# A change to a kernel

A Trainium2 kernel in raw Bass. Each change is traced through the code before it is run; then its result is given, and at the end why.

## The inputs

From the reference program:

~~~python
kernel_name = 'mk_pixart_resid_d2_seqx_r8_7837e1'
~~~

The reference program's inputs, by name, type and shape:

~~~text
x: float32 [16, 128, 128]
cond_1024: float32 [16, 128]
ctx_1024: float32 [16, 77, 128]
L0_xcond_attn1_wq: float32 [128, 1024]
L0_xcond_attn1_wk: float32 [128, 1024]
L0_xcond_attn1_wv: float32 [128, 1024]
L0_xcond_attn1_wo: float32 [1024, 128]
L0_xcond_attn1_bo: float32 [128]
L0_xcond_attn2_wq: float32 [128, 1024]
L0_xcond_attn2_wk: float32 [128, 1024]
L0_xcond_attn2_wv: float32 [128, 1024]
L0_xcond_attn2_wo: float32 [1024, 128]
L0_xcond_attn2_bo: float32 [128]
L0_xcond_ff_w1: float32 [128, 1024]
L0_xcond_ff_b1: float32 [1024]
L0_xcond_ff_w2: float32 [512, 128]
L0_xcond_ff_b2: float32 [128]
L0_xcond_norm1_w: float32 [128, 256]
L0_xcond_norm1_b: float32 [256]
L0_xcond_norm2_w: float32 [128, 256]
L0_xcond_norm2_b: float32 [256]
L0_xcond_norm3_w: float32 [128, 256]
L0_xcond_norm3_b: float32 [256]
L0_ffn_sg: float32 [352, 128]
L0_ffn_su: float32 [352, 128]
L0_ffn_sd: float32 [128, 352]
L0_ffn_rg: float32 [7, 352, 128]
L0_ffn_ru: float32 [7, 352, 128]
L0_ffn_rd: float32 [7, 128, 352]
L0_ffn_wr: float32 [7, 128]
L0_ffn_rb: float32 [7]
L1_xcond_q_mu: float32 [1, 1, 128]
L1_xcond_q_logsig: float32 [1, 1, 128]
L1_xcond_lnkv_g: float32 [128]
L1_xcond_lnkv_b: float32 [128]
L1_xcond_lnq_g: float32 [128]
L1_xcond_lnq_b: float32 [128]
L1_xcond_lnm_g: float32 [128]
L1_xcond_lnm_b: float32 [128]
L1_xcond_lnp_g: float32 [128]
L1_xcond_lnp_b: float32 [128]
L1_xcond_wk: float32 [128, 128]
L1_xcond_bk: float32 [128]
L1_xcond_wv: float32 [128, 128]
L1_xcond_bv: float32 [128]
L1_xcond_wq: float32 [128, 128]
L1_xcond_bq: float32 [128]
L1_xcond_wu: float32 [128, 128]
L1_xcond_bu: float32 [128]
L1_xcond_w1: float32 [128, 128]
L1_xcond_b1: float32 [128]
L1_xcond_w2: float32 [128, 128]
L1_xcond_b2: float32 [128]
L1_ffn_w_gate: float32 [128, 8]
L1_ffn_b_gate: float32 [8]
L1_ffn_W1: float32 [8, 128, 512]
L1_ffn_b1: float32 [8, 512]
L1_ffn_W2: float32 [8, 512, 128]
L1_ffn_b2: float32 [8, 128]
~~~

## The kernel

This version passes the check below. Parts that the changes do not touch are left out, as marked.

~~~python
from contextlib import ExitStack
import concourse.bass as bass
from concourse import mybir
F32 = mybir.dt.float32
I32 = mybir.dt.int32
ALU = mybir.AluOpType
ACT = mybir.ActivationFunctionType
X = mybir.AxisListType.X
P = 128
B = 16
D = 128
C = 77
H = 16
DH = 64
INNER = H * DH
NCH = INNER // P
QH = 4
FF = 512
EPS = 1e-5
TOK = B * P
EA, IA = 7, 352
CA = -(-IA // P)
EB, FB = 8, 512
# ... lines 24 to 29 left out
ROW = D + 2
NSLOT = 4
N_STEPS = 12
SCORE_STEP = (0, 1, 2, 3, 4, 5, 6, 7)
SUM_STEP = (1, 2, 3, 4, 5, 6, 7, 8)
TURN_STEP = (2, 3, 4, 5, 7, 8, 9, 10)
EXP_RING = 3
G2_HEADS = (range(0, 3), range(3, 6), range(6, 8), range(8, 11), range(11, 14), range(14, 16))
FILL = [
    (("h2T", "v2_0"), ("g2_5",)),
    (("a2_0", "a2_1"), ("a2_2", "wo2", "rank")),
    (("q1_1",), ("k1_0",)),
    (("k1_1", "a2_3"), ("q1_0",)),
# ... lines 43 to 56 stand in the diff
PROJ_USES = [(n, STREAM[n], "dve" if n in ON_DVE else "act") for parts in FILL for part in parts for n in part]
NBANK = 3
FIRST_TILES = 2
# ... lines 60 to 63 left out
PAD_PARTS = 8
RANK_AT = [last + 3 for _, last in PARTS["a"][:-1]]
SLOT_STEPS = {
# ... lines 67 to 112 left out
def slot_steps(*names):
    found = [(4 * (it + 1) + g + phase, name, it, g) for its, kinds in SLOT_STEPS.items() for name in names if name in kinds
             for it in its for g, phase in zip(ROUTING_AT.get(name, range(4)), kinds[name])]
    return [step[1:] for step in sorted(found)]
# ... lines 117 to 123 stand in the diff
    if name[:2] == "v2":
        return i in V2_BLOCK
    if name == "hT":
        return i in range(len(X_GROUPS))
    if name == "rank":
        return i in RANK_AT
# ... lines 130 to 136 stand in the diff
        for name, _, eng in PROJ_USES:
            if not present(i, name):
# ... lines 139 to 142 left out
            plan[i, name] = (bank, full, done[eng], last[bank])
            last[bank] = (eng, done[eng])
# ... lines 145 to 150 stand in the diff
    return {steps[n]: (*found[n], places.index(n)) for n in places}.get
def last_of(i, *kinds, first=False):
    return [n for n, _, _ in PROJ_USES if n[:2] in kinds and present(i, n)][0 if first else -1]
def is_iteration(i, n):
    return isinstance(i, int) and i == n
def at(i, count):
    return count(i)
def from_one(eng, sem, count):
    if not isinstance(count, int) or count >= 1:
        eng.wait_ge(sem, count)
# ... lines 161 to 165 left out
def program(nc, A, row_names, out):
    PLAN = proj_plan()
    with ExitStack() as ctx:
# ... lines 169 to 171 left out
        def sb1(name, *shape, dt=F32):
            return phase1.enter_context(nc.sbuf_tensor("sb_" + name, list(shape), dt))
        def sem(name):
            return ctx.enter_context(nc.semaphore(name))
        eye = sb("eye", P, P)
# ... lines 177 to 182 left out
        cols = sb("cols", P, 24 + EB * FB // P)
# ... lines 184 to 201 left out
        sent_a, att_or_sent = (sb(n, P, B * ROW) for n in ("sent", "att_or_sent"))
# ... lines 203 to 211 left out
        h1T = sb1("h1T", P, B, P)
        ctxT = sb1("ctxT", P, B * C)
        cond_t = sb1("cond_t", P, B)
        nw = sb1("norm_w", P, 3, 2 * D)
        ada = sb1("ada", P, 3, 2, B)
        watt = sb1("watt", P, 2, 4, INNER)
        w1 = sb1("ff_w1", P, 2 * FF)
        w2 = sb1("ff_w2", P, FF // P, D)
# ... lines 220 to 239 stand in the diff
        phase1.close()
        w2b = sb("w2b", P, EB, FB // P, D)
        b1_cols = cols[:, 24:24 + EB * FB // P].rearrange("p (e c) -> p e c", e=EB)
        b2b = sb("b2b", P, EB, D)
        up_w = sb("up_w", P, NSLOT, 2 * CA * P)
        S = sb("S", P, B, D)
# ... lines 246 to 266 left out
        bex = sb("bex", 1, NR)
        lgmax, nmax, esum, rsum, rcol, nbias = (sb(n, P, B) for n in ("lgmax", "nmax", "esum", "rsum", "rcol", "nbias"))
# ... lines 269 to 281 stand in the diff
            R[name] = rows[:, at_col:at_col + n]
            at_col += n
        wks, wvs, wqTs, wus, w1s, w2s = (slot_w[:, n, :] for n in range(6))
        lnkv_g, lnkv_b, lnq_g, lnq_b, lnm_g, lnm_b, bk, bq, sb1_, bv = (cols[:, 14 + n:15 + n] for n in range(10))
        bank = [ctx.enter_context(nc.psum_tensor(f"bank{n}", [P, 512], F32)) for n in range(8)]
        proj = bank[0:NBANK]
        def quads(t):
            return t[:, :].rearrange("p (h n) -> p h n", h=QH)
        score = [quads(t) for t in bank[3:5]]
        trans = [quads(t) for t in bank[5:7]]
# ... lines 292 to 298 stand in the diff
        pre_T = sem("pre_T")
        pre_act = sem("pre_act")
        proj_full = sem("proj_full")
        emptied = {"act": sem("proj_act"), "dve": sem("proj_dve")}
        score_done, max_done, sub_done, exp_done = (
            sem(n) for n in ("score_done", "max_done", "sub_done", "exp_done"))
        row_sum_done, rden_done, norm_done, T_done, probT_ready, pv_done, o_kept = (
            sem(n) for n in ("row_sum_done", "rden_done", "norm_done", "T_done", "probT_ready", "pv_done", "o_kept"))
        gelu_done = sem("gelu_done")
        ln_step, ln_root = ({s: sem(n + s) for s in ("B", "CA")} for n in ("ln_step", "ln_root"))
# ... lines 309 to 312 left out
        v2_stored, v2_in = sem("v2_stored"), [sem(f"v2_in{n}") for n in range(2)]
# ... lines 314 to 326 left out
        sh_T_done, sh_T_ready, sh_up_done, sh_act_done, sh_h_ready, sh_y_done, sh_added = (
            sem("sh_" + n) for n in ("T_done", "T_ready", "up_done", "act_done", "h_ready", "y_done", "added"))
# ... lines 329 to 333 left out
        var_ready, root_ready = ({k: sem(f"sl_{n}_{k}") for k in "qmo"} for n in ("var_ready", "root_ready"))
        shift_ready, z_normed = ({k: sem(f"sl_{n}_{k}") for k in "qm"} for n in ("shift_ready", "z_normed"))
        zT_done, zT_ready = ({k: sem(f"sl_{n}_{k}") for k in "qm"} for n in ("zT_done", "zT_ready"))
# ... lines 337 to 349 left out
        def tiles(g):
            return range(4 * g, 4 * g + 4)
# ... lines 352 to 357 stand in the diff
        N_SMALL = 4
        NORM_STEPS = 4
# ... lines 360 to 364 left out
        def _(sp):
# ... lines 366 to 370 left out
            sp.dma_start(eye[:, :], A["eye"]).then_inc(ld_small, 16)
            sp.dma_start(cols[:, :], A["cols"]).then_inc(ld_small, 16)
# ... lines 373 to 386 stand in the diff
            sp.dma_start(down[:, :, :, :], A["down"]).then_inc(ld_moe, 16)
            sp.dma_start(tri[:, :], A["tri"]).then_inc(ld_moe, 16)
            sp.dma_start(tok_ids[:, :, :], A["tok_ids"]).then_inc(ld_slot, 16)
            sp.dma_start(wgate[:, :], A["wgate"]).then_inc(ld_slot, 16)
# ... lines 391 to 417 stand in the diff
                         A["cond"].rearrange("b d -> (b d)").partition_broadcast(P)).then_inc(ld_cond, 16)
            def place(x, m):
# ... lines 420 to 462 left out
        def _(pe):
# ... lines 464 to 480 left out
            def use(i, name):
                bank, _, _, free = PLAN[i, name]
                if free is not None:
                    pe.wait_ge(emptied[free[0]], at(i, lambda j: PLAN[j, name][3][1]))
                return proj[bank]
            def qk_proj(i, name, w, src, half, n):
# ... lines 487 to 490 left out
                mm.then_inc(proj_full, 1)
            def v_proj(i, name, w, src, half, n):
                t = use(i, name)
                pe.matmul(t[0:n, :], src, w[:, half * 512:(half + 1) * 512],
# ... lines 495 to 504 stand in the diff
                    pe.wait_ge(sub_done, at(i, lambda t: units_before(t) + u))
                for h in range(QH):
                    for r in range(2):
                        p = slice(DH * r, DH * r + DH)
# ... lines 509 to 512 left out
            def cross_score(i, u, j):
                if not (units_before(i) + u < 2):
                    pe.wait_ge(sub_done, at(i, lambda t: units_before(t) + u - 1))
                first = C * ((i - 1) % 2)
                pe.matmul(score[u % 2][:, :, 0:C], h2T[:, :], g2[:, QH * j:QH * (j + 1), first:first + C],
                          start=True, stop=True).then_inc(score_done, 1)
            def wait_context(i, j):
                made = [(t, f"g2_{n}") for n, some in enumerate(G2_HEADS) if set(some) & set(range(QH * j, QH * (j + 1)))
# ... lines 521 to 543 stand in the diff
                pe.wait_ge(emptied[eng], at(i, lambda j: PLAN[j - ago, name][2]))
            def fill(i, name):
                half = int(name[-1]) if name[-1] in "01" and "_" in name else 0
                if STREAM[name] == "N" and i == -1:
                    pe.wait_ge(pre_act, 1)
                if STREAM[name] == "N" and i + 1 in [first for first, _ in X_GROUPS]:
# ... lines 550 to 561 stand in the diff
                        emptied_by(i, "a2_3")
                    b, t = i - i % 2, use(i, name)
                    for n, h in enumerate(G2_HEADS[int(name[-1])]):
                        mm = pe.matmul(t[:, n * 2 * C:(n + 1) * 2 * C], a2[:, h, :], ctxT[:, b * C:(b + 2) * C],
# ... lines 566 to 591 stand in the diff
                    pe.wait_ge(pre_dve, x_normed(i))
                    for b in range(first, last):
                        mm = pe.transpose(t[:, (b - first) * P:(b - first + 1) * P], z_all[:, b, :], eye[:, :])
                    mm.then_inc(proj_full, 1)
# ... lines 596 to 608 left out
                if name == "ffout":
# ... lines 610 to 613 left out
                    mm.then_inc(proj_full, 1)
# ... lines 615 to 619 left out
                if name == "logit":
                    t = use(i, name)
                    emptied_by(i, "zT")
                    pe.matmul(t[:, 0:EA], zT[:, :], wr[:, :], start=True, stop=True).then_inc(proj_full, 1)
# ... lines 624 to 632 left out
            def iteration(i, S):
                scored, turned = units(S, SCORE_STEP), units(S, TURN_STEP)
                for k in range(N_STEPS):
                    if scored(k) and scored(k)[0] == "A" and scored(k)[1] % 2 == 0:
                        _, j, u = scored(k)
# ... lines 638 to 640 left out
                    if scored(k) and scored(k)[0] == "B":
                        _, j, u = scored(k)
                        if j == 0:
                            emptied_by(i, "h2T")
                        wait_context(i, j)
                        cross_score(i, u, j)
                    for name in FILL[k][0]:
# ... lines 648 to 665 stand in the diff
            turns(1, 5)
            pe.wait_ge(pre_act, 5)
            iteration(0, streams(0))
# ... lines 669 to 679 left out
            def sh_down(g):
                pe.wait_ge(sh_h_ready, CA * (g + 1))
# ... lines 682 to 710 left out
            def turn_rows(x, q, u):
                m, r = NSLOT * q + u + 2, (u + 2) % NSLOT
                if exists(m, NBLK[x]):
                    pe.wait_ge(blk_in[r], 16 * (q + 1 + (u + 2) // NSLOT + IN_BEFORE[x][r]))
                    pe.transpose(bank[0][:, 0:P], blk_x[:, r, 0:D], eye[:, :]).then_inc(xT_done[x], 1)
# ... lines 716 to 841 left out
        def _(act):
            def turned(first, last):
                for g in range(first, last):
                    act.wait_ge(pre_T, g + 1)
                    if g >= 1:
                        ins = act.activation(ctxT[:, 4 * (g - 1) * C:4 * g * C].rearrange("p (n c) -> p n c", n=4),
                                             trans[g % 2][:, :, 0:C], ACT.Copy)
                    else:
                        for b in range(FIRST_TILES):
                            ins = act.activation(h1T[:, b, :], trans[g % 2][:, b, :], ACT.Identity,
                                                 bias=ada[:, 0, 1, b:b + 1], scale=ada[:, 0, 0, b:b + 1])
                    ins.then_inc(pre_act, 1)
            act.wait_ge(pre_dve, PRE_ADA)
            turned(0, 1)
            def empty(i, name, dst, src=None, **kw):
                bank = PLAN[i, name][0]
                act.wait_ge(proj_full, at(i, lambda j: PLAN[j, name][1]))
                act.activation(dst, src(proj[bank]), kw.pop("f", ACT.Copy), **kw).then_inc(emptied["act"], 1)
# ... lines 860 to 863 left out
            def modulated(i, name, dst, norm, b):
                empty(i, name, dst[:, :], lambda t: t[:, 0:P], f=ACT.Identity,
                      bias=ada[:, norm, 1, bass.ds(b, 1)], scale=ada[:, norm, 0, bass.ds(b, 1)])
            def fill(i, name):
                half = int(name[-1]) if "_" in name else 0
# ... lines 869 to 874 stand in the diff
                          lambda t: t[:, 0:len(some) * 2 * C].rearrange("p (c n) -> p c n", n=2 * C))
                if name[:2] in ("q1", "k1"):
                    empty(i, name, {"q1": q1T, "k1": k1T}[name[:2]][:, wide, :], lambda t: chunks(t, P))
                if name[:2] == "v1":
                    empty(i, name, v1[:, head8, :], lambda t: heads(t, P))
# ... lines 880 to 888 stand in the diff
                    for b in range(first, last):
                        ins = act.activation(h1T[:, b, :], proj[PLAN[i, name][0]][:, (b - first) * P:(b - first + 1) * P],
                                             ACT.Identity, bias=ada[:, 0, 1, b:b + 1], scale=ada[:, 0, 0, b:b + 1])
                    ins.then_inc(emptied["act"], 1)
# ... lines 893 to 898 left out
            def second_weights(part):
                tiles_ = slice(*PARTS["a"][part])
                act.wait_ge(exp_in["a"], part + 1)
                act.activation(wgt2[:, tiles_], top2[:, tiles_], ACT.Exp).then_inc(exp_out["a"], 1)
            def iteration(i, S):
                scored, turned = units(S, SCORE_STEP), units(S, TURN_STEP)
                for k in range(N_STEPS):
                    if k == AT["exp"] and i in RANK_AT:
                        second_weights(RANK_AT.index(i))
                    for name in FILL[k][0]:
                        if present(i, name) and name not in ON_DVE:
# ... lines 910 to 935 stand in the diff
            for i in range(1, B + 2):
                iteration(i, streams(i))
# ... lines 938 to 940 left out
            def sh_turned(g):
                act.wait_ge(sh_T_done, g + 1)
                act.activation(group_of(zsT, g), bank[0][:, :], ACT.Copy).then_inc(sh_T_ready, 1)
            sh_turned(0)
            second_weights(len(PARTS["a"]) - 1)
            for g in range(G):
                for c in range(CA):
                    w = min(P, IA - c * P)
                    act.wait_ge(sh_up_done, CA * g + c + 1)
# ... lines 950 to 953 left out
            def turned_rows(x, q, u, nblk):
                m = NSLOT * q + u + 2
                if exists(m, nblk):
                    act.wait_ge(xT_done[x], m + 1)
                    act.activation(blk_xT[:, u % 2, :], bank[0][:, 0:P], ACT.Copy).then_inc(xT_ready[x], 1)
            def step_a(q, u):
                n, v, here = NSLOT * q + u, 1 - u % 2, u % 2
                turned_rows("a", q, u, NR)
                if exists(n + 1, NR):
                    act.wait_ge(up_done["a"], n + 2)
                    act.activation(blk_act[:, v, 0:CA * P], bank[1 + v][:, 0:CA * P], ACT.Silu).then_inc(act_done["a"], 1)
            skewed(NR, step_a)
            act.wait_ge(ld_slot, 48)
            act.activation(es_b[:, :], R["q_logsig"], ACT.Exp).then_inc(exp_out["a"], 1)
# ... lines 968 to 991 left out
            def scaled(it, g, k, scale, bias):
                act.wait_ge(zT_done[k], nth("turn_" + k, it, g))
                act.activation(group_of(zsT, g), bank[2 * g][:, :], ACT.Identity, scale=scale, bias=bias).then_inc(zT_ready[k], 1)
            for step, it, g in slot_steps("norm_q", "scale_q", "exp", "shares", "norm_m", "scale_m", "gelu", "choice_exp"):
# ... lines 996 to 999 left out
                if step == "scale_q" and it == SLOT_ITERS:
                    act.wait_ge(zT_done["q"], nth("turn_q", it, g))
                    act.activation(group_of(zsT, g), bank[2 * g][:, :], ACT.Copy).then_inc(zT_ready["q"], 1)
# ... lines 1003 to 1017 left out
                if step == "gelu":
                    act.wait_ge(hid_done, nth("layer1", it, g))
                    act.activation(group_of(hid, g), bank[2 * g + 1][:, :], ACT.Gelu, bias=sb1_).then_inc(hid_ready, 1)
                if step == "choice_exp":
                    act.wait_ge(exp_in["b"], len(PARTS["b"]))
                    act.activation(hot1[:, 0:EB * B], hot2[:, 0:EB * B], ACT.Exp).then_inc(exp_out["b"], 1)
# ... lines 1024 to 1037 left out
        def _(dve):
# ... lines 1039 to 1061 left out
            def context_moments(g):
                if g == 0:
                    dve.wait_ge(pre_T, 5)
                some = range(4 * g, 4 * g + 4)
# ... lines 1066 to 1117 left out
            def filled(i, name):
                dve.wait_ge(proj_full, at(i, lambda j: PLAN[j, name][1]))
            def stand():
                dve.sem_inc(fence, 1)
            def variances(key, b, parts, between=None):
                stand()
                for n, src, _, _ in parts:
                    ins = dve.bn_stats(st[n][:, :], src)
                ins.then_inc(ln_step[key], 1)
                if between:
                    between()
                dve.wait_ge(ln_step[key], LN_STEPS * b + 1)
                stand()
                for n, _, _, _ in parts:
                    ins = dve.bn_aggr(mv[:, n, :], st[n][:, :])
                ins.then_inc(ln_step[key], 1)
                dve.wait_ge(ln_step[key], LN_STEPS * b + 2)
                stand()
                c = slice(parts[0][0], parts[-1][0] + 1)
                dve.tensor_scalar(rsq[:, 0, c], mv[:, c, 1], EPS, None, ALU.add).then_inc(ln_step[key], 1)
            def normed_parts(key, b, parts):
                dve.wait_ge(ln_root[key], b + 1)
                stand()
                for n, src, dst, ready in parts:
                    dve.tensor_scalar(dst[:, :], src, mv[:, n, 0:1], rstd[:, n:n + 1],
                                      ALU.subtract, ALU.mult).then_inc(ready, 1)
            def residual(i, name, dst, rest):
                filled(i, name)
                dve.tensor_tensor(dst, bank_of(i, name)[:, 0:D], rest, ALU.add).then_inc(emptied["dve"], 1)
                dve.wait_ge(emptied["dve"], at(i, lambda j: PLAN[j, name][2]))
            def tile(t, b):
                return t[:, bass.ds(b, 1), :].rearrange("p a d -> p (a d)")
            def softmax_in(i, s, u):
                n = P if s == "A" else C
                s_in = score[u % 2][:, :, 0:n]
                dve.wait_ge(score_done, at(i, lambda t: units_before(t) + u + 1))
                dve.tensor_reduce(smax[:, u % 2, :], s_in, X, ALU.max).then_inc(max_done, 1)
                dve.wait_ge(max_done, at(i, lambda t: units_before(t) + u + 1))
# ... lines 1156 to 1165 stand in the diff
                dve.reciprocal(rden[:, u % 2, :], row_sum[:, u % 2, :]).then_inc(rden_done, 1)
            rt_steps = {"a": 0, "b": 0}
            def routing(x, part):
# ... lines 1169 to 1201 left out
                if x == "a" and not final:
                    dve.wait_ge(emptied["dve"], PLAN[RANK_AT[part] - 2, "logit"][2])
# ... lines 1204 to 1224 left out
                else:
                    i = RANK_AT[part]
                    filled(i, "rank")
                    dve.tensor_copy(ranks[:, 0:2 * w], bank_of(i, "rank")[:, 0:2 * w]).then_inc(emptied["dve"], 1)
                    dve.wait_ge(emptied["dve"], PLAN[i, "rank"][2])
# ... lines 1230 to 1314 left out
            def iteration(i, S):
                scored, summed = units(S, SCORE_STEP), units(S, SUM_STEP)
                c = i - 2
                for k in range(N_STEPS):
# ... lines 1319 to 1325 stand in the diff
                        variances("B", c, [(2, xb[:, :], zB, z_ready["B"])])
                    if k == AT["wo2"] + 1 and "C" in S:
                        normed_parts("B", c, [(2, xb[:, :], zB, z_ready["B"])])
                    if k == AT["gate"] and "C" in S:
                        filled(i, "gate")
                        dve.tensor_tensor(gpre[:, :, :], bank_of(i, "gate")[:, :].rearrange("p (c n) -> p c n", c=4),
                                          cols[:, 10:14].unsqueeze(2).broadcast_to([P, 4, P]),
                                          ALU.add).then_inc(emptied["dve"], 1)
                    if k == AT["glu"] and "C" in S:
                        filled(i, "lin")
# ... lines 1336 to 1342 stand in the diff
                        if "A" in S:
                            if i == 0:
                                dve.wait_ge(rows_added, 1)
                            if i in [first for first, _ in X_GROUPS]:
                                dve.wait_ge(rows_added, 3 + 2 * [first for first, _ in X_GROUPS].index(i))
                            residual(i, "wo1", xa[:, :], tile(x0b, i))
                            parts += [(1, xa[:, :], zA, z_ready["A"])]
                        if "C" in S:
                            dve.wait_ge(xbx_ready, c + 1)
                            residual(i, "ffout", tile(x_sb, c), xbx[:, :])
# ... lines 1353 to 1362 stand in the diff
                                          ALU.add).then_inc(emptied["dve"], 1)
                    early_norms(i, k)
# ... lines 1365 to 1377 left out
            for g in range(G):
                from_one(dve, sh_y_done, g - 1)
                for c in range(CA):
                    w = min(P, IA - c * P)
                    dve.wait_ge(sh_act_done, CA * g + c + 1)
                    dve.tensor_tensor(sh_h[g % 2][0:w, c, :], bank[1 + CA + c][0:w, :], sh_act[0:w, c, :],
                                      ALU.mult).then_inc(sh_h_ready, 1)
# ... lines 1385 to 1388 left out
            def step_a(q, u):
# ... lines 1390 to 1393 left out
                if exists(n + 1, NR):
                    dve.wait_ge(act_done["a"], n + 2)
                    dve.tensor_tensor(blk_h[:, v, 0:CA * P], bank[3 + v][:, 0:CA * P], blk_act[:, v, 0:CA * P],
                                      ALU.mult).then_inc(h_ready["a"], 1)
# ... lines 1398 to 1414 left out
            def measured(g, src, k):
# ... lines 1416 to 1424 left out
                dve.scalar_tensor_tensor(rsq_all[:, 0, c], mv_all[:, c, 1], 1.0, eps[:, c], ALU.mult, ALU.add).then_inc(var_ready[k], 1)
            def shifted_by(it, g, k):
# ... lines 1427 to 1429 left out
                dve.scalar_tensor_tensor(nbias[:, c], mv_all[:, c, 0], -1.0, rstd_all[:, c], ALU.mult, ALU.mult).then_inc(
# ... lines 1431 to 1433 left out
            for step, it, g in slot_steps("add", "measure_q", "shift_q", "max", "share_sum", "updated", "measure_m", "shift_m",
# ... lines 1435 to 1475 left out
                if step == "centre":
                    scale = es_b[:, :] if it < 0 else R["lnp_g"]
# ... lines 1478 to 1512 left out
        def _(pool):
# ... lines 1514 to 1551 left out
            def early_scatter(i, k):
                for part, rank_at in enumerate(RANK_AT):
# ... lines 1554 to 1558 left out
                    if (i, k) == (rank_at + 2, SCATTER_FROM):
                        pool.wait_ge(zeroed, 32 * PAD_PARTS)
# ... lines 1561 to 1565 left out
                        scatter_one("a", n % 2, first + n // 2)
            def iteration(i, S):
# ... lines 1568 to 1576 stand in the diff
                    if "C" in S and k == AT["wo2"]:
                        norm_root("B", i - 2, 2, 3)
                    if k == AT["sums"] and S & set("AC"):
                        norm_root("CA", i, 0 if "C" in S else 1, 2 if "A" in S else 1)
                    if "C" in S and k == AT["wo2"] + 1:
                        pool.wait_ge(emptied["dve"], at(i, lambda j: PLAN[j, "wo2"][2]))
                        if i == 2:
                            pool.wait_ge(rows_added, 2)
                        if i - 2 in [first for first, _ in X_GROUPS]:
                            pool.wait_ge(rows_added, 4 + 2 * [first for first, _ in X_GROUPS].index(i - 2))
# ... lines 1587 to 1589 left out
                if "A" in S:
                    pool.wait_ge(emptied["dve"], at(i, lambda j: PLAN[j, "wo1"][2]))
# ... lines 1592 to 1601 left out
            pool.wait_ge(ld_rows, 48)
# ... lines 1603 to 1642 left out
                ins = pool.tensor_tensor(group(cb2, g), group(cb2, g), R["b2"].unsqueeze(1).broadcast_to([P, 4, D]), ALU.add)
# ... lines 1644 to 1665 left out
def layout(I):
    import numpy as np
    arr = {
# ... lines 1669 to 1676 stand in the diff
    }
    col_list = [I[f"L0_xcond_norm{n}_b"].reshape(2, D) for n in (1, 2, 3)]
    col_list += [I["L0_xcond_ff_b1"].reshape(2 * FF // P, P)]
# ... lines 1680 to 1698 left out
    for x, n, first in (("a", NREG["a"] * P, 2 * TOK), ("b", NREG["b"] * P, TOK)):
# ... lines 1700 to 1718 left out
~~~

## The check

Each version is built for the chip and then run in the instruction-level simulator with its race detector on. The run must end, and the outputs must be finite and agree with the reference within bounds. A version can fail by a data race, a semaphore race, a deadlock, NaN or inf, wrong values, a read of memory that it has not written, or a refusal by the build. The simulator fills memory that was never written with NaN and refuses most reads of bytes that still belong to an earlier tile.

## Change 1, to the kernel above

~~~diff
--- before.py
+++ after.py
@@ -43,14 +43,17 @@
     (("h3T", "v2_1"), ("g2_4",)),
     (("g2_0", "g2_1", "g2_3"), ("gate",)),
     (("lin",), ()),
-    (("v1_1",), ()),
-    (("wo1",), ("g2_2", "ffout")),
-    ((), ("hT",)),
-    ((), ("v1_0", "zT")),
-    (("logit",), ()),
+    (("v1_1",), ("b2_0",)),
+    (("wo1", "b2_1"), ("g2_2", "ffout")),
+    (("v2_2",), ("hT", "b2_2")),
+    (("b2_3",), ("v2_3",)),
+    (("zT", "v1_0"), ("logit",)),
 ]
+CHUNKS = -(-H * C // P)
+HEAD_END = [QH * C * (j + 1) // P if j + 1 < QH else CHUNKS for j in range(QH)]
+UNIT_CHUNKS = [range(HEAD_END[j - 1] if j else 0, HEAD_END[j]) for j in range(QH)]
 AT = {"wo2": 2, "gate": 5, "gelu": 6, "glu": 6, "sums": 9, "logit": 10, "exp": 5, "rank": 2}
-STREAM = {n: s for s, names in (("A", "wo1"), ("B", "a2_0 a2_1 a2_2 a2_3 g2_0 g2_1 g2_2 g2_3 g2_4 g2_5 h2T v2_0 v2_1"),
+STREAM = {n: s for s, names in (("A", "wo1"), ("B", "a2_0 a2_1 a2_2 a2_3 b2_0 b2_1 b2_2 b2_3 g2_0 g2_1 g2_2 g2_3 g2_4 g2_5 h2T v2_0 v2_1 v2_2 v2_3"),
                                 ("C", "wo2 h3T gate lin ffout zT logit"),
                                 ("X", "hT rank"), ("N", "q1_0 q1_1 k1_0 k1_1 v1_0 v1_1")) for n in names.split()}
 ON_DVE = ("gate", "lin", "ffout", "logit", "wo1", "wo2", "rank")
@@ -117,7 +120,7 @@
 def streams(i):
     return {s for s, b in (("A", i), ("B", i - 1), ("C", i - 2), ("N", i + 1)) if 0 <= b < B}
 def present(i, name):
-    if name[:2] == "a2":
+    if name[:2] in ("a2", "b2"):
         return i == 0
     if name[:2] == "g2":
         return i in range(B) and i % 2 == int(name[-1]) // 3
@@ -130,7 +133,15 @@
     return STREAM[name] in streams(i)
 def v2_blocks(b):
     return -(-C * (b + 1) // P)
-V2_BLOCK = {i: v2_blocks(i) - 1 for i in range(B) if v2_blocks(i) > v2_blocks(i - 1)}
+V2_BLOCK = {i + 1: v2_blocks(i) - 1 for i in range(B) if v2_blocks(i) > v2_blocks(i - 1)}
+def v2_pieces(n):
+    found, last = [], min(P * (n + 1), B * C)
+    for b in range(P * n // C, -(-last // C)):
+        first, end = max(P * n, C * b), min(last, C * (b + 1))
+        found.append((b, first - C * b, end - C * b, first - P * n, end - P * n))
+    return found
+def v2_stores(n):
+    return 2 * sum(len(v2_pieces(m)) for m in range(n))
 def proj_plan():
     full, done, last, plan = 0, {"act": 0, "dve": 0}, [None] * NBANK, {}
     for i in range(-1, B + 2):
@@ -145,6 +156,8 @@
     return plan
 def units_before(i):
     return sum(QH * (("A" in streams(j)) + ("B" in streams(j))) for j in range(-1, i))
+def pairs_before(i):
+    return sum(QH // 2 for j in range(-1, i) if "A" in streams(j))
 def units(S, steps):
     found = [(s, j) for s in "AB" for j in range(QH)]
     places = [n for n, (s, _) in enumerate(found) if s in S]
@@ -220,20 +233,21 @@
         q1T, k1T = (sb1(n, P, NCH, P) for n in ("q1T", "k1T"))
         g2 = sb1("g2", P, H, 2 * C)
         v1 = sb1("v1", P, H, DH)
-        v2 = sb1("v2", C, 2, H, DH)
+        v2 = sb1("v2", P, 2, CHUNKS, D)
         v2_rows = sb1("v2_rows", P, INNER)
         shifted = sb1("shifted", P, 2, QH, P)
         expd = sb1("expd", P, EXP_RING, QH, P)
+        expd2 = sb1("expd2", P, H, C)
         probT = sb1("probT", P, 2, QH, P)
+        probT2 = sb1("probT2", P, CHUNKS, P)
         smax = sb1("smax", P, 2, QH)
         row_sum = sb1("row_sum", P, 2, QH)
         rden = sb1("rden", P, 2, QH)
-        oT = {s: sb1("oT" + s, P, NCH, P) for s in "AB"}
+        oT = sb1("oT", P, NCH, P)
         xa, xb, xbx = (sb1(n, P, D) for n in ("xa", "xb", "xbx"))
         zA, zB, zC = (sb1("z" + s, P, D) for s in "ABC")
         h2T, h3T, zT = (sb1(n, P, P) for n in ("h2T", "h3T", "zT"))
         gpre = sb1("gpre", P, FF // P, P)
-        gact = sb1("gact", P, FF // P, P)
         glu = sb1("glu", P, FF // P, P)
         st = [sb1(f"st{n}", P, 6) for n in range(3)]
         mv, rsq, rstd = sb1("mv", P, 3, 2), sb1("rsq", P, 3, 3), sb1("rstd", P, 3)
@@ -269,13 +283,14 @@
         rows_a = nc.dram_tensor("rows_a", (NREG["a"] * P, ROW), F32, kind="Internal").ap()
         rows_b = nc.dram_tensor("rows_b", (NREG["b"] * P, ROW), F32, kind="Internal").ap()
         back_a = nc.dram_tensor("back_a", (2 * TOK + NREG["a"] * P, D), F32, kind="Internal").ap()
-        v2_all = nc.dram_tensor("v2_all", (B * C, INNER), F32, kind="Internal").ap()
+        v2_all = nc.dram_tensor("v2_all", (B * H * C, D), F32, kind="Internal").ap()
         back_b = nc.dram_tensor("back_b", (TOK + NREG["b"] * P, D), F32, kind="Internal").ap()
-        wq, wk = (watt[:, 0, j, :] for j in range(2))
-        wv = [watt[:, a, 2, :] for a in range(2)]
+        wq, wk, wv = (watt[:, 0, j, :] for j in range(3))
         qk2_w = g2[:, :, :].rearrange("p h n -> p (h n)")[:, 0:2 * NCH * P].rearrange("p (j c n) -> p j c n", j=2, c=NCH)
         a2 = watt[:, 1, 0:2, :].rearrange("p j (h n) -> p (j h) n", n=P)
-        wo = [watt[:, a, 3, :].rearrange("p (c n) -> p c n", c=NCH) for a in range(2)]
+        wo = watt[:, 0, 3, :].rearrange("p (c n) -> p c n", c=NCH)
+        b2 = watt[:, 1, 2:4, :].rearrange("p j n -> p (j n)")
+        vo2_w = sent_a[:, 0:2 * NCH * P].rearrange("p (j c n) -> p j c n", j=2, c=NCH)
         R = {}
         at_col = 0
         for name, n in row_names:
@@ -292,7 +307,7 @@
         pvo = quads(bank[7])
         ld_x, ld_small, ld_att1, ld_att2, ld_ff, ld_ctx = (
             sem(n) for n in ("ld_x", "ld_small", "ld_att1", "ld_att2", "ld_ff", "ld_ctx"))
-        ld_wo2 = sem("ld_wo2")
+        ld_vo2 = sem("ld_vo2")
         ld_x_first, ld_rows, rows_added = sem("ld_x_first"), sem("ld_rows"), sem("rows_added")
         pre_dve = sem("pre_dve")
         pre_ada = sem("pre_ada")
@@ -352,6 +367,8 @@
         NBLK = {"a": NR, "b": NB}
         N_EXP, PICKS = {"a": EA, "b": EB}, {"a": 2, "b": 1}
         IN_BEFORE = {"a": [0] * NSLOT, "b": [len(range(u, NR, NSLOT)) for u in range(NSLOT)]}
+        def exp_of(i, s, j):
+            return expd[:, (QH * i + j) % EXP_RING, :, :] if s == "A" else expd2[:, QH * j:QH * (j + 1), :]
         def first_phase_over(eng):
             eng.wait_ge(emptied["dve"], PLAN[B + 1, "logit"][2])
             eng.wait_ge(z_kept, B + 1)
@@ -373,14 +390,14 @@
             for j in range(3):
                 sp.dma_start(watt[:, 0, j, :], A["att_w"][j]).then_inc(ld_att1, 16)
             sp.dma_start(ctx_n[:, :, :], A["ctx"].rearrange("b c d -> c b d")).then_inc(ld_ctx, 16)
-            sp.dma_start(wv[1], A["att_w"][3]).then_inc(ld_att2, 16)
             for j in range(2):
                 sp.dma_start(qk2_w[:, j, :, :], A["att2_qk"][j].rearrange("(c p) n -> p c n", p=P)).then_inc(ld_att2, 16)
             sp.dma_start(rows[:, :], A["rows"].partition_broadcast(P)).then_inc(ld_rows, 16)
-            sp.dma_start(wo[0], A["att_wo"][0].rearrange("(c p) n -> p c n", p=P)).then_inc(ld_rows, 16)
+            sp.dma_start(wo, A["att_wo"][0].rearrange("(c p) n -> p c n", p=P)).then_inc(ld_rows, 16)
             sp.dma_start(wr[:, :], A["wr_t"]).then_inc(ld_rows, 16)
             load_x(FIRST_TILES, B, ld_x)
-            sp.dma_start(wo[1], A["att_wo"][1].rearrange("(c p) n -> p c n", p=P)).then_inc(ld_wo2, 16)
+            for j, w in enumerate((A["att2_v"], A["att_wo"][1])):
+                sp.dma_start(vo2_w[:, j, :, :], w.rearrange("(c p) n -> p c n", p=P)).then_inc(ld_vo2, 16)
             sp.dma_start(w1[:, :], A["ff_w1"]).then_inc(ld_ff, 16)
             sp.dma_start(w2[:, :, :], A["ff_w2"].rearrange("(c p) n -> p c n", p=P)).then_inc(ld_ff, 16)
             sp.dma_start(gate_up[:, :], A["gate_up"][EA]).then_inc(ld_moe, 16)
@@ -391,27 +408,33 @@
             sp.dma_start(slot_w[:, :, :], A["slot_w"].rearrange("n p d -> p n d")).then_inc(ld_slot, 16)
             def store_values(i):
                 n = V2_BLOCK[i]
-                last = min(P, B * C - P * n)
-                sp.wait_ge(emptied["act"], max(PLAN[i, "v2_0"][2], PLAN[i, "v2_1"][2]))
-                sp.dma_start(v2_all[P * n:P * n + last, :], v2_rows[0:last, :]).then_inc(v2_stored, 16)
+                by_batch = v2_all.rearrange("(b h k) d -> b k h d", h=H, k=C)
+                for half in range(2):
+                    sp.wait_ge(emptied["act"], max(PLAN[i, f"v2_{2 * half + j}"][2] for j in range(2)))
+                    for b, k0, k1, p0, p1 in v2_pieces(n):
+                        sp.dma_start(by_batch[b, k0:k1, 8 * half:8 * half + 8, :],
+                                     v2_rows[p0:p1, :].rearrange("p (h d) -> p h d", h=8)).then_inc(v2_stored, 16)
             def load_values(b):
-                sp.wait_ge(v2_stored, 16 * v2_blocks(b))
+                sp.wait_ge(v2_stored, 16 * v2_stores(v2_blocks(b)))
                 if b >= 2:
-                    sp.wait_ge(pv_done, units_before(b) // 2)
-                sp.dma_start(v2[:, b % 2, :, :].rearrange("c h d -> c (h d)"),
-                             v2_all[C * b:C * (b + 1), :]).then_inc(v2_in[b % 2], 16)
+                    sp.wait_ge(proj_full, PLAN[b, "wo2"][1])
+                whole, first = CHUNKS - 1, H * C * b
+                sp.dma_start(v2[:, b % 2, 0:whole, :],
+                             v2_all[first:first + whole * P, :].rearrange("(c p) d -> p c d", p=P)).then_inc(v2_in[b % 2], 16)
+                sp.dma_start(v2[0:H * C - whole * P, b % 2, whole, :],
+                             v2_all[first + whole * P:first + H * C, :]).then_inc(v2_in[b % 2], 16)
             def values(i):
                 if i in V2_BLOCK:
                     store_values(i)
-                load_values(i)
+                load_values(i - 1)
             def empty_rows(n):
                 for t, pad, x in ((rows_a, A["pad_a"], "a"), (rows_b, A["pad_b"], "b")):
                     each = -(-NREG[x] // PAD_PARTS)
                     part = slice(P * each * n, P * min(each * (n + 1), NREG[x]))
                     sp.dma_start(*(v[part, :].rearrange("(p n) d -> p (n d)", p=P) for v in (t, pad))).then_inc(zeroed, 16)
-            for i in range(B):
+            for i in range(1, B + 1):
                 values(i)
-                if 1 <= i <= PAD_PARTS:
+                if i <= PAD_PARTS:
                     empty_rows(i - 1)
             first_phase_over(sp)
             sp.dma_start(cb2[:, :, :].rearrange("p b d -> p (b d)"),
@@ -495,10 +518,16 @@
                           start=True, stop=True).then_inc(proj_full, 1)
             def turn(i, name, src):
                 pe.transpose(use(i, name)[:, 0:P], src[:, :], eye[:, :]).then_inc(proj_full, 1)
-            def o_proj(i, name, s, w):
+            def o_proj(i, name):
                 t = use(i, name)
                 for c in range(NCH):
-                    mm = pe.matmul(t[:, 0:D], oT[s][:, c, :], w[:, c, :], start=(c == 0), stop=(c == NCH - 1))
+                    mm = pe.matmul(t[:, 0:D], oT[:, c, :], wo[:, c, :], start=(c == 0), stop=(c == NCH - 1))
+                mm.then_inc(proj_full, 1)
+            def cross_out(i, name):
+                t = use(i, name)
+                for c in range(CHUNKS):
+                    k = min(P, H * C - P * c)
+                    mm = pe.matmul(t[:, 0:D], probT2[0:k, c, :], v2[0:k, i % 2, c, :], start=(c == 0), stop=(c == CHUNKS - 1))
                 mm.then_inc(proj_full, 1)
             def score_pair(i, u, j):
                 if not (units_before(i) + u < 2):
@@ -521,23 +550,26 @@
                         for t in (i - 1, i) if present(t, f"g2_{n}") and (t < i or n >= 3)]
                 if made:
                     pe.wait_ge(emptied["act"], max(PLAN[use_][2] for use_ in made))
-            def prob_turn(i, u, s):
-                n = P if s == "A" else C
+            def prob_turn(i, u, s, j):
                 pe.wait_ge(norm_done, at(i, lambda t: units_before(t) + u + 1))
                 if not (units_before(i) + u < 2):
                     pe.wait_ge(probT_ready, at(i, lambda t: units_before(t) + u - 1))
-                for h in range(QH):
-                    mm = pe.transpose(trans[u % 2][0:n, h, :], expd[:, (units_before(i) + u) % EXP_RING, h, 0:n], eye[:, :])
+                if s == "A":
+                    for h in range(QH):
+                        mm = pe.transpose(trans[u % 2][:, h, :], expd[:, (QH * i + j) % EXP_RING, h, :], eye[:, :])
+                else:
+                    for n, c in enumerate(UNIT_CHUNKS[j]):
+                        k = min(P, H * C - P * c)
+                        mm = pe.transpose(trans[u % 2][0:k, n, :],
+                                          expd2[:, :, :].rearrange("p h c -> p (h c)")[:, P * c:P * c + k], eye[:, :])
                 mm.then_inc(T_done, 1)
-            def pv_pair(i, u, s, j):
-                n, v = (P, v1) if s == "A" else (C, v2[:, (i - 1) % 2, :, :])
+            def pv_pair(i, u, j):
                 pe.wait_ge(probT_ready, at(i, lambda t: units_before(t) + u + 1))
-                if not (units_before(i) + u < 2):
-                    pe.wait_ge(o_kept, at(i, lambda t: (units_before(t) + u - 1) // 2))
+                from_one(pe, o_kept, pairs_before(i) + j // 2)
                 for h in range(QH):
                     for r in range(2):
-                        mm = pe.matmul(pvo[DH * r:DH * r + DH, h, :], v[:, 8 * (j // 2) + 2 * h + r, :],
-                                       probT[0:n, (u - 1 + r) % 2, h, :], start=True, stop=True)
+                        mm = pe.matmul(pvo[DH * r:DH * r + DH, h, :], v1[:, 8 * (j // 2) + 2 * h + r, :],
+                                       probT[:, (u - 1 + r) % 2, h, :], start=True, stop=True)
                 mm.then_inc(pv_done, 1)
             def emptied_by(i, name, ago=0):
                 eng = [e for n, _, e in PROJ_USES if n == name][0]
@@ -550,12 +582,21 @@
                     emptied_by([first for first, _ in X_GROUPS].index(i + 1), "hT")
                 if name.startswith("a2"):
                     if name == "a2_0":
-                        pe.wait_ge(ld_att2, 48)
+                        pe.wait_ge(ld_att2, 32)
                     t, j = use(i, name), int(name[-1])
                     p = slice(DH * (j % 2), DH * (j % 2) + DH)
                     for h in range(QH):
                         c = 4 * (j // 2) + h
                         mm = pe.matmul(t[:, h * P:(h + 1) * P], qk2_w[p, 1, c, :], qk2_w[p, 0, c, :], start=True, stop=True)
+                    mm.then_inc(proj_full, 1)
+                if name.startswith("b2"):
+                    if name == "b2_0":
+                        pe.wait_ge(ld_vo2, 32)
+                    t, j = use(i, name), int(name[-1])
+                    p = slice(DH * (j % 2), DH * (j % 2) + DH)
+                    for h in range(QH):
+                        c = 4 * (j // 2) + h
+                        mm = pe.matmul(t[:, h * P:(h + 1) * P], vo2_w[p, 0, c, :], vo2_w[p, 1, c, :], start=True, stop=True)
                     mm.then_inc(proj_full, 1)
                 if name.startswith("g2"):
                     if i == 0:
@@ -566,26 +607,25 @@
                                        start=True, stop=True)
                     mm.then_inc(proj_full, 1)
                 if name.startswith("v2"):
-                    if i == 0:
-                        pe.wait_ge(ld_att2, 48)
+                    if i == 1:
+                        emptied_by(0, "b2_3")
                     rows_ = slice(P * V2_BLOCK[i], min(P * V2_BLOCK[i] + P, B * C))
-                    v_proj(i, name, wv[1], ctxT[:, rows_], half, rows_.stop - rows_.start)
+                    v_proj(i, name, b2, ctxT[:, rows_], int(name[-1]), rows_.stop - rows_.start)
                 if name.startswith("q1"):
                     qk_proj(i, name, wq, h1T[:, i + 1, :], half, P)
                 if name.startswith("k1"):
                     qk_proj(i, name, wk, h1T[:, i + 1, :], half, P)
                 if name.startswith("v1"):
-                    v_proj(i, name, wv[0], h1T[:, i + 1, :], half, P)
+                    v_proj(i, name, wv, h1T[:, i + 1, :], half, P)
                 if name == "wo1":
                     if i == 0:
                         pe.wait_ge(ld_rows, 48)
-                    pe.wait_ge(o_kept, at(i, lambda t: units_before(t) // 2 + QH // 2))
-                    o_proj(i, name, "A", wo[0])
+                    pe.wait_ge(o_kept, pairs_before(i) + QH // 2)
+                    o_proj(i, name)
                 if name == "wo2":
-                    pe.wait_ge(o_kept, at(i, lambda t: units_before(t) // 2))
-                    if is_iteration(i, 2):
-                        pe.wait_ge(ld_wo2, 16)
-                    o_proj(i, name, "B", wo[1])
+                    pe.wait_ge(probT_ready, units_before(i))
+                    pe.wait_ge(v2_in[i % 2], 32 * (i // 2))
+                    cross_out(i, name)
                 if name == "hT":
                     first, last = X_GROUPS[i]
                     t = use(i, name)
@@ -648,18 +688,15 @@
                         if present(i, name):
                             fill(i, name)
                     if turned(k):
-                        prob_turn(i, turned(k)[2], turned(k)[0])
+                        prob_turn(i, turned(k)[2], turned(k)[0], turned(k)[1])
                     for name in FILL[k][1]:
                         if present(i, name):
                             fill(i, name)
-                    if turned(k) and turned(k)[1] % 2:
-                        s, j, u = turned(k)
+                    if turned(k) and turned(k)[0] == "A" and turned(k)[1] % 2:
+                        _, j, u = turned(k)
                         if j == 1:
-                            if s == "A":
-                                emptied_by(i, last_of(i - 1, "v1"), 1)
-                            else:
-                                pe.wait_ge(v2_in[(i - 1) % 2], 16 * ((i - 1) // 2 + 1))
-                        pv_pair(i, u, s, j)
+                            emptied_by(i, last_of(i - 1, "v1"), 1)
+                        pv_pair(i, u, j)
             pe.wait_ge(ld_att1, 48)
             iteration(-1, streams(-1))
             pe.wait_ge(ld_ctx, 16)
@@ -869,6 +906,9 @@
                 wide, head8 = slice(4 * half, 4 * half + 4), slice(8 * half, 8 * half + 8)
                 if name[:2] == "a2":
                     empty(i, name, a2[:, QH * half:QH * (half + 1), :], lambda t: chunks(t, P))
+                if name[:2] == "b2":
+                    j = int(name[-1])
+                    empty(i, name, b2[:, j * 512:(j + 1) * 512], lambda t: t[:, :])
                 if name[:2] == "g2":
                     some = G2_HEADS[half]
                     empty(i, name, g2[:, some[0]:some[-1] + 1, :],
@@ -880,9 +920,11 @@
                 if name[:2] == "v2":
                     n = V2_BLOCK[i]
                     last = min(P, B * C - P * n)
-                    if n and name == last_of(i, "v2", first=True):
-                        act.wait_ge(v2_stored, 16 * n)
-                    empty(i, name, v2_rows[0:last, half * 512:(half + 1) * 512], lambda t: t[0:last, :])
+                    if name == "v2_0":
+                        from_one(act, v2_stored, 16 * v2_stores(n))
+                    if name == "v2_2":
+                        act.wait_ge(v2_stored, 16 * (v2_stores(n) + len(v2_pieces(n))))
+                    empty(i, name, v2_rows[0:last, half % 2 * 512:(half % 2 + 1) * 512], lambda t: t[0:last, :])
                 if name == "hT":
                     first, last = X_GROUPS[i]
                     act.wait_ge(proj_full, PLAN[i, name][1])
@@ -910,26 +952,32 @@
                             fill(i, name)
                     if k == AT["gelu"] and "C" in S:
                         act.wait_ge(emptied["dve"], at(i, lambda j: PLAN[j, "gate"][2]))
-                        act.activation(gact[:, :, :], gpre[:, :, :], ACT.Gelu).then_inc(gelu_done, 1)
+                        act.activation(gpre[:, :, :], gpre[:, :, :], ACT.Gelu).then_inc(gelu_done, 1)
                     if turned(k):
-                        s, _, u = turned(k)
-                        n = P if s == "A" else C
+                        s, j, u = turned(k)
                         act.wait_ge(T_done, at(i, lambda t: units_before(t) + u + 1))
-                        act.activation(probT[0:n, u % 2, :, :], trans[u % 2][0:n, :, :], ACT.Copy).then_inc(probT_ready, 1)
+                        if s == "A":
+                            act.activation(probT[:, u % 2, :, :], trans[u % 2][:, :, :], ACT.Copy).then_inc(probT_ready, 1)
+                        else:
+                            some = UNIT_CHUNKS[j]
+                            act.activation(probT2[:, some[0]:some[-1] + 1, :], trans[u % 2][:, 0:len(some), :],
+                                           ACT.Copy).then_inc(probT_ready, 1)
                     if scored(k):
-                        s, _, u = scored(k)
+                        s, j, u = scored(k)
                         n = P if s == "A" else C
                         act.wait_ge(sub_done, at(i, lambda t: units_before(t) + u + 1))
-                        from_one(act, T_done, units_before(i) + u + 1 - EXP_RING)
-                        act.activation(expd[:, (units_before(i) + u) % EXP_RING, :, 0:n], shifted[:, u % 2, :, 0:n], ACT.Exp,
-                                       scale=DH ** -0.5).then_inc(exp_done, 1)
+                        if s == "A":
+                            from_one(act, T_done, units_before(i - (j < EXP_RING)) + (j - EXP_RING) % QH + 1 if QH * i + j >= EXP_RING else 0)
+                        elif j == 0:
+                            from_one(act, T_done, units_before(i))
+                        act.activation(exp_of(i, s, j), shifted[:, u % 2, :, 0:n], ACT.Exp, scale=DH ** -0.5).then_inc(exp_done, 1)
                     for name in FILL[k][1]:
                         if present(i, name) and name not in ON_DVE:
                             fill(i, name)
-                    if turned(k) and turned(k)[1] % 2:
-                        s, j, u = turned(k)
-                        act.wait_ge(pv_done, at(i, lambda t: (units_before(t) + u + 1) // 2))
-                        act.activation(oT[s][:, 4 * (j // 2):4 * (j // 2) + 4, :], pvo[:, :, :], ACT.Copy).then_inc(o_kept, 1)
+                    if turned(k) and turned(k)[0] == "A" and turned(k)[1] % 2:
+                        _, j, u = turned(k)
+                        act.wait_ge(pv_done, pairs_before(i) + j // 2 + 1)
+                        act.activation(oT[:, 4 * (j // 2):4 * (j // 2) + 4, :], pvo[:, :, :], ACT.Copy).then_inc(o_kept, 1)
             iteration(-1, streams(-1))
             turned(1, 5)
             iteration(0, streams(0))
@@ -1156,10 +1204,9 @@
                 from_one(dve, exp_done, units_before(i) + u - 1)
                 dve.tensor_tensor(shifted[:, u % 2, :, 0:n], s_in, smax[:, u % 2, :].unsqueeze(2).broadcast_to([P, QH, n]),
                                   ALU.subtract).then_inc(sub_done, 1)
-            def softmax_sums(i, s, u):
-                n = P if s == "A" else C
+            def softmax_sums(i, s, j, u):
                 dve.wait_ge(exp_done, at(i, lambda t: units_before(t) + u + 1))
-                dve.tensor_reduce(row_sum[:, u % 2, :], expd[:, (units_before(i) + u) % EXP_RING, :, 0:n], X, ALU.add).then_inc(row_sum_done, 1)
+                dve.tensor_reduce(row_sum[:, u % 2, :], exp_of(i, s, j), X, ALU.add).then_inc(row_sum_done, 1)
                 dve.wait_ge(row_sum_done, at(i, lambda t: units_before(t) + u + 1))
                 if not (units_before(i) + u < 2):
                     dve.wait_ge(norm_done, at(i, lambda t: units_before(t) + u - 1))
@@ -1319,7 +1366,7 @@
                     if scored(k):
                         softmax_in(i, scored(k)[0], scored(k)[2])
                     if summed(k) and k != AT["sums"]:
-                        softmax_sums(i, summed(k)[0], summed(k)[2])
+                        softmax_sums(i, *summed(k))
                     if k == AT["wo2"] and "C" in S:
                         dve.wait_ge(xab_ready, c + 1)
                         residual(i, "wo2", xb[:, :], tile(x0b, c))
@@ -1336,7 +1383,7 @@
                         dve.wait_ge(gelu_done, c + 1)
                         for n in range(FF // P):
                             ins = dve.scalar_tensor_tensor(glu[:, n, :], bank_of(i, "lin")[:, n * P:(n + 1) * P],
-                                                           cols[:, 6 + n:7 + n], gact[:, n, :], ALU.add, ALU.mult)
+                                                           cols[:, 6 + n:7 + n], gpre[:, n, :], ALU.add, ALU.mult)
                         ins.then_inc(emptied["dve"], 1)
                     if k == AT["sums"]:
                         parts = []
@@ -1353,10 +1400,10 @@
                             dve.wait_ge(z_kept, c + 1)
                             parts = [(0, tile(x_sb, c), zC, z_ready["C"])] + parts
                         if parts:
-                            variances("CA", i, parts, lambda: softmax_sums(i, summed(k)[0], summed(k)[2]) if summed(k) else None)
+                            variances("CA", i, parts, lambda: softmax_sums(i, *summed(k)) if summed(k) else None)
                             normed_parts("CA", i, parts)
                         elif summed(k):
-                            softmax_sums(i, summed(k)[0], summed(k)[2])
+                            softmax_sums(i, *summed(k))
                     if k == AT["logit"] and "C" in S:
                         filled(i, "logit")
                         dve.tensor_tensor(tile(logits, c)[:, 0:EA], bank_of(i, "logit")[:, 0:EA], R["rb"],
@@ -1568,9 +1615,9 @@
                 summed = units(S, SUM_STEP)
                 for k in range(N_STEPS):
                     if summed(k):
-                        s, _, u = summed(k)
+                        s, j, u = summed(k)
                         n = P if s == "A" else C
-                        e = expd[:, (units_before(i) + u) % EXP_RING, :, 0:n]
+                        e = exp_of(i, s, j)
                         pool.wait_ge(rden_done, at(i, lambda t: units_before(t) + u + 1))
                         pool.tensor_tensor(e, e, rden[:, u % 2, :].unsqueeze(2).broadcast_to([P, QH, n]),
                                            ALU.mult).then_inc(norm_done, 1)
@@ -1669,8 +1716,9 @@
         "x": I["x"], "ctx": I["ctx_1024"], "cond_t": I["cond_1024"].T,
         "norm_w": np.stack([I[f"L0_xcond_norm{n}_w"] for n in (1, 2, 3)]),
         "eye": np.eye(P, dtype=np.float32),
-        "att_w": np.stack([I[f"L0_xcond_attn{n}"] for n in ("1_wq", "1_wk", "1_wv", "2_wv")]),
+        "att_w": np.stack([I[f"L0_xcond_attn{n}"] for n in ("1_wq", "1_wk", "1_wv")]),
         "att2_qk": np.stack([I[f"L0_xcond_attn2_w{j}"].T for j in "qk"]),
+        "att2_v": I["L0_xcond_attn2_wv"].T,
         "att_wo": np.stack([I[f"L0_xcond_attn{a}_wo"] for a in (1, 2)]),
         "ff_w1": I["L0_xcond_ff_w1"], "ff_w2": I["L0_xcond_ff_w2"],
         "wr_t": I["L0_ffn_wr"].T,
~~~

### Trace

1. The hunks, in order.
- FILL and constants: b2_0..b2_3, v2_2 and v2_3 join the three projection banks; zT and logit move; CHUNKS and UNIT_CHUNKS are new.
- `present`: b2 only at i=0. V2_BLOCK shifts by one iteration. `v2_pieces`, `v2_stores` and `pairs_before` are new.
- SBUF: v2 becomes [P,2,10,D]; expd2 and probT2 are new; one oT remains; gact goes.
- Views: v2_all is (B*H*C, D); b2 is `watt[:,1,2:4,:]`; vo2_w lies in sent_a. ld_vo2 replaces ld_wo2.
- SP: loads, stores in halves and pieces, two loads per batch on v2_in.
- PE: `cross_out`, B transposes by chunk, pv for A only, new wait counts.
- ACT: b2 and v2 emptying, in-place Gelu, copies into probT2, new exp waits.
- DVE and Pool use `exp_of`. Layout: att_w of three, att2_v.

2. Chunk geometry. H*C = 1232, CHUNKS = 10, HEAD_END = 2, 4, 7, 10. Units own chunks 0-1, 2-3, 4-6, 7-9. Last columns read are 255, 511, 895 and 1231, against columns ready at those units of 308, 616, 924 and 1232. No chunk reads a head not yet normalised, since norm_done is cumulative. At most three transposes go into a bank of four slots.

3. Head order. b2_j slot h multiplies rows of head 8(j//2)+2h+j%2 and lands at position 4j+h. a2_j uses the same `p`, `c` and position, so scores and values share the permutation. `vo2_w[p,0,c,:]` is wv_h transposed, so the matmul gives wv_h @ wo_h, [128,128]. `cross_out` sums over (head, key), giving [token, D]. The algebra holds.

4. Does chunk 9 read unwritten bytes? The transpose writes trans[0:80, 2, :] and ACT copies all 128 partitions. Unit j=3 has odd u, bank trans[1]. At i=1 the A units have already filled all four slots of it. The stale finite rows land in probT2[80:128, 9], while `probT2[0:k, c, :]` and `v2[0:k, ...]` stop at k=80. For i=16 the bank still holds earlier data. Nothing unwritten is consumed.

5. b2 inputs. vo2_w needs 2048 columns; sent_a has 16*130 = 2080. ld_vo2 receives 2*16 and PE waits 32. ACT empties b2_0..3 at i=0, and PE at i=1 runs `emptied_by(0, "b2_3")` before v2. Could Pool or DVE write sent_a before i=0 ends? Its writers are in left-out lines. Routed rows depend on stream C, starting at i=2, but no printed line decides it. ld_att2 now gets 32 and is waited at 32; ld_rows still gets 48.

6. Value stores. V2_BLOCK starts {1:0, 2:1, ...}; 77 < 128, so at most one block is added per iteration. Block 0 has pieces (0, 0..77, rows 0..77) and (1, 0..51, rows 77..128). v2_stores(1) = 4. At block 0, v2_0 skips its wait, v2_2 waits 16*(0+2) = 32, exactly the first half's two DMAs. The second half cannot be issued before ACT empties v2_3, so no other increments can fill that count. At block 1, v2_0 waits 64. `half % 2` gives columns 0 and 512. Block 9 ends at row 1232.

7. Value loads. `load_values(i-1)` waits all stores issued so far, an exact total. Batch b>=2 waits proj_full of wo2 in iteration b, the reader of batch b-2. PE at i=2 waits v2_in[0] >= 32; at i=9, v2_in[1] >= 128 (batches 1,3,5,7); at i=17, v2_in[1] >= 256 (eight odd batches, two DMAs each). Only full sums are used, which fits the Trainium skill's DMA page on shared semaphores. Rows 0..1151 fill nine chunks and 80 rows the tenth.

8. Can SP, ACT and PE circle? At step 9 ACT waits for half 0, which needs v2_0 (step 0) and v2_1 (step 4) of the same iteration. Before it SP passed load_values(i-2), needing v2_3 of i-1 and wo2 of i-2, both past. At i+1 step 1, wo2 needs load i-1, needing v2_3 at step 10 of i. No cycle.

9. Banks with three slots. On even i the order is wo1, g2_2, ffout, v2_2, so v2_2 waits for DVE's wo1 residual at k=9. DVE reaches it after sums at k=8, needing exp of k=7, already scored. v2_3 may wait for ffout, emptied straight after wo1. DVE waits for logit at k=10 while PE issues it at 11; steps 10 and 11 on PE need norm_done, probT_ready, z_ready and emptying by ACT or, from before k=10, by DVE, all produced by then. DVE's order wo2, rank, gate, lin, wo1, ffout, logit matches the plan.

10. The expd ring. A unit 4i+j uses slot mod 3. For j=3 the wait is units_before(i)+1, unit 0. For i=1, j=0 it is units_before(0)+2, unit 1, previous index 1, same slot 1. Slots match. B waits T_done >= units_before(i) at j=0, covering every transpose of the last batch from expd2.

11. probT2 reuse. wo2 reads at step 1 after `pe.wait_ge(probT_ready, units_before(i))`. ACT overwrites from step 7 after a later T_done. The Trainium skill's TensorE page says matmuls complete in program order, so that T_done implies wo2 has finished. trans reuse still waits probT_ready for u-2, incremented for both streams.

12. pv and oT. A-only pairs: at i=1, j=1 PE waits o_kept 2, and j=3 waits 3; ACT waits pv_done 3 and 4. wo1 waits 4. oT is rewritten in the next iteration behind a pv_done issued after wo1.

13. gpre in place. ACT waits for gate; DVE reads after gelu_done. The later ffout residual waits emptied["dve"], which covers glu, before the next gate write.

14. Space. Added: v2 2048, expd2 4928, probT2 5120; removed: oT 4096, gact 2048. Net 5952 bytes per partition. The total cannot be formed from the printed lines. New operands are FP32, matmul outputs fit a bank, and contraction sizes match.

15. Phase end. The last logit implies wo2 of i=17, hence all loads, stores and copies, so reuse after `first_phase_over` is covered.

16. Weighing: no fault follows from the printed lines. Riskiest is probT2/v2 against wo2, closed by `pe.wait_ge(v2_in[i % 2], 32 * (i // 2))`, the proj_full wait in `load_values`, and PE order. What stays open is the unseen early use of sent_a and the 5952-byte growth. The forecast is a pass.

Verdict before the run: it passes the check (chance of passing: 82 in 100).

### Result

The version passed the check. It also gave the right result on a Trainium2 chip.

## Why change 1 passed

A near version failed with a data race:

~~~text
PsumBankConflict: PSUM bank conflict (core 0): PE WRITE(bank0) and the earlier PE WRITE(bank0) both use PSUM bank 0, partitions 0-31, and nothing orders them: the earlier instruction is PE instruction #130 and engine PE is only synchronized with PE instructions through #120. PSUM collision: two Tensor Engine matmuls from different row tiles (stationary operands at SBUF partitions 0 and 64, tiling mode 64x128) write the same PSUM bank quadrant (partitions 0-127 and 0-127) without ordering. The PE array runs different row tiles of one tiling mode concurrently; on trn2 this is NRT error 1004 (PSUM_COLLISION) at 4 or more fp32 columns per matmul and silently wrong sums at 1-2 columns.
[cut]
~~~

From that version to this one:

~~~diff
--- before.py
+++ after.py
@@ -594,6 +594,7 @@
                         pe.wait_ge(ld_vo2, 32)
                     t, j = use(i, name), int(name[-1])
+                    p = slice(DH * (j % 2), DH * (j % 2) + DH)
                     for h in range(QH):
-                        c, p = (QH * j + h) // 2, slice(DH * (h % 2), DH * (h % 2) + DH)
+                        c = 4 * (j // 2) + h
                         mm = pe.matmul(t[:, h * P:(h + 1) * P], vo2_w[p, 0, c, :], vo2_w[p, 1, c, :], start=True, stop=True)
                     mm.then_inc(proj_full, 1)
~~~

`b2_0` to `b2_3` each issue four matmuls into one projection bank, with 64-partition stationary operands. The four have no wait between them. What keeps this right is `p = slice(DH * (j % 2), DH * (j % 2) + DH)` set once before the `h` loop: every matmul of one `b2_j` starts at SBUF partition 0, or every one at 64. The row tile changes only between different `b2_j`, where `use` chooses another bank or waits on `emptied`.

The near version took `p` from `h % 2`, so neighbouring matmuls into one bank alternated between partitions 0 and 64. Its message says this: two PE writes to bank 0 with "stationary operands at SBUF partitions 0 and 64, tiling mode 64x128". The message names no code line, but the two versions differ only in the `b2` matmuls, and the version with one `p` per `b2_j` passed. The deciding rule, different row tiles may not write one bank at once, is in the message and in the Trainium skill's PSUM page. Program order on PE does not order them.

`c = 4 * (j // 2) + h` also gives `b2` the head order of `a2`. The near version's natural order differs from it; its values are not run.

The trace in hindsight. The forecast was right. The trace did not name the main risk: step 3 used the shared `p` and `c` only for head order, and no step asked whether two row tiles write one bank. On banks, step 14 checked only that outputs fit one. Recounting confirms 5952 bytes, v2_in sums 32, 128 and 256, and ring slot 1 for i=1, j=0. Step 5 rested on left-out writers of `sent_a`, step 14 on an unseen total, and step 9 partly on unseen bank assignment. The result settles that the build fits, that no race on `sent_a` was reported and that the run ends. The chip run separately gave the right result.

To carry over. When a change adds matmuls contracting over 64 partitions, check that all those of one tiling mode written to one PSUM bank quadrant without a wait or an explicit drain between them have stationary operands at the same start partition, since PE issue order does not order different row tiles of one tiling mode.
